# A change to a kernel

A Trainium2 kernel in raw Bass. Each change is traced through the code before it is run; then its result is given, and at the end why.

## The inputs

From the reference program:

~~~python
kernel_name = 'mk_conv_attn_hybrid_d2_conv_nchw128_bec5f7'
~~~

The reference program's inputs, by name, type and shape:

~~~text
x: float32 [32, 128, 32, 32]
L0_conv_weight: float32 [128, 128, 3, 3]
L0_conv_bias: float32 [128]
L1_attn_rx_theta: float32 [8]
L1_attn_ry_theta: float32 [8]
L1_attn_w_comb: float32 [128, 128]
L1_attn_b_comb: float32 [128]
L1_attn_w1: float32 [512, 8]
L1_attn_b1: float32 [512]
L1_attn_w2: float32 [128, 512]
L1_attn_b2: float32 [128]
L1_attn_g1: float32 [128]
L1_attn_beta1: float32 [128]
L1_attn_g2: float32 [128]
L1_attn_beta2: float32 [128]
L1_ffn_router_w: float32 [128, 8]
L1_ffn_router_b: float32 [8]
L1_ffn_expert_w: float32 [8, 128, 128]
L1_ffn_expert_b: float32 [8, 128]
~~~

## The kernel

This version passes the check below. Parts that the changes do not touch are left out, as marked.

~~~python
import math
from contextlib import ExitStack
import numpy as np
import concourse.bass as bass
from concourse import mybir
F32 = mybir.dt.float32
F16 = mybir.dt.float16
BF16 = mybir.dt.bfloat16
I32 = mybir.dt.int32
ALU = mybir.AluOpType
ACT = mybir.ActivationFunctionType
AX = mybir.AxisListType
IMAGES, C, SIDE, TOKENS = 32, 128, 32, 1024
PADDED = SIDE + 2
GROUP_CHANNELS = 4
BLOCKS = TOKENS // 128
HALF = TOKENS // 2
HEADS, D = 16, 8
QUADS = HEADS // 4
FEATURES, HIDDEN, CHUNKS = 8, 512, 4
PARTS = 3
STACK = PARTS * PARTS * FEATURES
EXPERTS, CHOSEN = 8, 2
GROUPS = QUADS * 2 * BLOCKS
PAIRS = 2 * GROUPS
RING = 6
STRIP = 32
SPLIT = 1024.0
SCORE_SCALE = 1.0 / (math.sqrt(D) * SPLIT * SPLIT)
DATA_SCALE = 512.0
WEIGHT_SCALE = 2.0 ** 14
TINY = 1e-30
EXPONENT_BITS = 0x7F800000
PAIR_PRODUCTS = ((0, 0), (0, 1), (1, 0))
ROUND = 1.5 * 2.0 ** 23
TURN_HI = 6.28125
TURN_LO = 2.0 * math.pi - 6.28125
HALF_SINE = (0.7071067781556869, -0.029462767169504807, 0.00036827228376790403,
             -2.1886103953064436e-06, 7.195782692868076e-09)
EPS = 1e-5
FIRST, LAST = -3, IMAGES + 1
OFFSET = {"pre": 3, "conv": 2, "keys": 1, "attend": 0, "finish": -1, "tail": -2}
STEADY_FIRST, STEADY_END, UNROLL, BODIES = 2, IMAGES - 3, 3, 9
# ... lines 44 to 63 left out
JOBS = schedule()
TOGETHER = (1, 3, 5, 7, 9, 17, 19, 25, 27, 29, 32, 34, 50)
IN_PARTS = ("conv", "combine", "project")
CONV_PARTS = ((0, 4, 7, 11, 14, 18, 21, 24, 27), (0, 4, 8, 12, 16, 20, 24, 27))
PROJECT_PARTS = (0, 4, 8, 12, 16)
def is_whole(kind, i, j):
    parts = {"conv": len(CONV_PARTS[i % 2]) - 1, "combine": 2, "project": len(PROJECT_PARTS) - 1}
    return j == parts.get(kind, j + 1) - 1
def banks_in(stages):
    return 1 if "attend" in stages else 4
def numbered(stages):
    out, number = [], 0
    for group, stage, kind, i, j in JOBS:
        if stage in stages:
            out.append((group, stage, kind, i, j, number))
            number += is_whole(kind, i, j)
    return out, number
def stages_of(step):
    if not isinstance(step, int):
        return tuple(OFFSET)
    return tuple(stage for stage, ahead in OFFSET.items() if 0 <= step + ahead < IMAGES)
START = [(-3, ("pre",)), (-2, ("conv",)), (-1, ("keys",)), (-2, ("pre",)), (-1, ("conv",)), (-1, ("pre",))]
SEQUENCE = START + [(step, stages_of(step)) for step in range(LAST + 1)]
def before(step, stages, count):
    if isinstance(step, int):
        return sum(count(of) for _, of in SEQUENCE[:SEQUENCE.index((step, stages))])
    each = count(stages)
    return step * each + (before(STEADY_FIRST, stages, count) - STEADY_FIRST * each)
def conv_hybrid(nc, x, conv_w, conv_b, group_mean, identity, theta, ry, w_comb, b_comb, w1, b1, w2, b2,
                g1, beta1, g2, beta2, router_w, router_b, expert_w, expert_b, earlier, out):
    ctx = ExitStack()
    with ctx:
        def sb(name, shape, dtype=F32):
            return ctx.enter_context(nc.sbuf_tensor(name, shape, dtype))
        def sem(name):
            return ctx.enter_context(nc.semaphore(name))
# ... lines 100 to 149 left out
        key_rows, query_rows = ([nc.dram_tensor(f"{name}_rows{n}", (2 * 128, TOKENS), F16, kind="Internal").ap()
# ... lines 151 to 165 left out
        offset1_bias = sb("offset1_bias", [128, C])
        feature_angle = sb("feature_angle", [128, BLOCKS, FEATURES])
        feature_turns = sb("feature_turns", [128, BLOCKS, FEATURES])
        feature_cos = sb("feature_cos", [128, BLOCKS, FEATURES])
        feature = sb("feature", [128, BLOCKS, FEATURES])
        feature_part = sb("feature_part", [128, PARTS, BLOCKS, FEATURES], BF16)
        feature_stack = sb("feature_stack", [128, BLOCKS, PARTS, PARTS, FEATURES], BF16)
        feature_t = sb("feature_t", [STACK, TOKENS], BF16)
        hidden = sb("hidden", [128, CHUNKS, HALF])
        gated = hidden[:].rearrange("p (n j) t -> p n j t", n=2)
        w_hidden_rest = scratch[0:FEATURES, 0, :].rearrange("p (a f) -> p a f", a=2)
        w_hidden_part = scratch[0:FEATURES, 1:3, :].rearrange("p a f -> p (a f)").bitcast(BF16) \
            [:, 0:PARTS * HIDDEN].rearrange("p (a f) -> p a f", a=PARTS)
        projected = attended
        normed2 = sb("normed2", [128, BLOCKS, C])
        normed3_halves = normed2[:].rearrange("p a c -> p (a c)").bitcast(F16).rearrange("p (v t) -> p v t", v=2)
        x2 = sb("x2", [128, BLOCKS, C])
        normed3, normed3_t = context, context_t
        logits_wide = sb("logits_wide", [128, BLOCKS, STRIP])
# ... lines 185 to 192 left out
        gates_unscaled = sb("gates_unscaled", [128, BLOCKS, EXPERTS])
# ... lines 194 to 198 left out
        mixed = x2
# ... lines 200 to 204 left out
        scores = [ctx.enter_context(nc.psum_tensor(f"scores{n}", [128, 2 * HALF], F32)) for n in range(3)]
        sums_acc = ctx.enter_context(nc.psum_tensor("sums_acc", [128, HALF], F32))
        bank = ctx.enter_context(nc.psum_tensor("bank", [128, HALF], F32))
        def bank_of(stages, number):
            place = number % banks_in(stages)
            return bank[:, :] if place == 0 else scores[(place - 1) // 2][:, (place - 1) % 2 * HALF:((place - 1) % 2 + 1) * HALF]
# ... lines 211 to 216 left out
        job_ready = sem("job_ready")
        job_taken = sem("job_taken")
# ... lines 219 to 230 left out
        normed_ready, normed_biased = sem("normed_ready"), sem("normed_biased")
        angle_ready = sem("angle_ready")
        halves_ready = sem("halves_ready")
        normed1_ready, x1_scaled, x1_bias_ready = sem("normed1_ready"), sem("x1_scaled"), sem("x1_bias_ready")
        normed2_ready, x2_ready = sem("normed2_ready"), sem("x2_ready")
        feature_ready = sem("feature_ready")
        normed3_ready, normed3_split = sem("normed3_ready"), sem("normed3_split")
        below_ready, weight_ready = sem("below_ready"), sem("weight_ready")
        gates_ready, gate_parts_ready = sem("gates_ready"), sem("gate_parts_ready")
        mixed_ready = sem("mixed_ready")
        image_stored = sem("image_stored")
        vector_step = sem("vector_step")
        pool_step = sem("pool_step")
        conv_loads = [(raw_conv, conv_w), (ident[:], identity)]
        expert_loads = [(raw_expert, expert_w)] + \
            [(raw_bias[STRIP * n:STRIP * (n + 1), :], expert_b[0:4 * EXPERTS, 0:4, :].rearrange("r a c -> r (a c)"))
             for n in range(3)]
        loads = [(bias_conv, conv_b.rearrange("c one -> one c").broadcast_to([128, C])),
                 (shift, theta), (ry_angle[:, 0, :], ry), (bias_combine, b_comb),
# ... lines 250 to 254 left out
        FILLS, PREPARED = 8, 3
        MOVES = 4
        def everywhere(row):
            return row[:, :].unsqueeze(1).broadcast_to([128, BLOCKS // 2, row.shape[1]])
        def blocks_of(half):
            return slice(4 * half, 4 * half + 4)
        def job_counter(step, stages):
            jobs, _ = numbered(stages)
            base = before(step, stages, lambda of: numbered(of)[1])
            where = {(kind, i, j): number for _, _, kind, i, j, number in jobs}
            return jobs, base, where
        def wait(engine, semaphore, value):
            if not isinstance(value, int) or value > 0:
                engine.wait_ge(semaphore, value)
        def steps(engine, body):
            first_loop, end_loop = (SEQUENCE.index((step, stages_of(step))) for step in (STEADY_FIRST, STEADY_END))
            for step, stages in SEQUENCE[1:first_loop]:
                body(step, step % UNROLL, stages)
            with engine.Fori(STEADY_FIRST, STEADY_END - BODIES + 1, BODIES) as first:
                for n in range(BODIES):
                    body(first + n, (STEADY_FIRST + n) % UNROLL, tuple(OFFSET))
            for step, stages in SEQUENCE[end_loop:]:
                body(step, step % UNROLL, stages)
        block = ctx.enter_context(nc.Block())
        @block.sync
        def _(sp):
# ... lines 281 to 286 left out
            for pairing in range(PARTS * PARTS):
                sp.dma_start(w_hidden[FEATURES * pairing:FEATURES * (pairing + 1), :],
                             w_hidden_part[:, pairing % PARTS, :]).then_inc(w_hidden_stacked, 16)
            def spill_keys(which):
                for n in range(2):
                    sp.dma_start(key_rows[which].rearrange("(h n s) t -> n h s t", n=2, s=2 * D)[n],
                                 turned[:, which, :]).then_inc(spill_done[which], 16)
                    sp.dma_start(query_rows[which].rearrange("(h n d) t -> n h d t", n=2, d=D)[n],
                                 turned[:, which, :]).then_inc(spill_done[which], 16)
            def move_keys(which):
                for q in range(2):
                    quad = 2 * which + q
                    for tile, rows_of in ((keys, key_rows[which]), (queries, query_rows[which])):
                        sp.dma_start(tile[:, quad, :],
                                     rows_of.rearrange("(n q s) t -> q n s t", q=2, s=STRIP)[q]) \
                            .then_inc(keys_moved[which], 16)
            def step_program(step, phase, stages):
                jobs, base, where = job_counter(step, stages)
                if "tail" in stages:
                    sp.wait_ge(job_taken, base + where["image", 1, 0] + 1)
                    sp.dma_start(out[step + OFFSET["tail"], :, :], image_out[:]).then_inc(image_stored, 16)
                if "attend" in stages:
                    if "tail" not in stages:
                        wait(sp, scores_ready, step * PAIRS)
                    sp.wait_ge(spill_done[1], 16 * MOVES * step + 16 * MOVES)
                    move_keys(1)
                if "conv" in stages and ("pre" in stages or "attend" not in stages):
                    sp.wait_ge(job_taken, base + where["conv", 1, 6] + 1)
                    sp.dma_start(image[:], x[step + OFFSET["pre"], :, :]).then_inc(image_loaded, 16)
                if "keys" in stages:
                    at = step + OFFSET["keys"]
                    sp.wait_ge(job_taken, base + where["key", 0, 0] + 1)
                    spill_keys(0)
                    sp.wait_ge(spill_done[0], 16 * MOVES * at + 16 * MOVES)
                    move_keys(0)
                    sp.wait_ge(job_taken, base + where["key", 1, 0] + 1)
                    spill_keys(1)
# ... lines 324 to 326 left out
        def _(pe):
            pe.wait_ge(conv_loaded, 16 * len(conv_loads))
            pe.wait_ge(filled, FILLS)
            pe.wait_ge(peaks_ready, 1)
            nc.tensor.matmul(bank[0:3, 0:128], peak[:], ident[:], start=True, stop=True).then_inc(peaks_moved, 1)
            pe.wait_ge(peaks_ready, 2)
            nc.tensor.matmul(bank[:, 128:131], ones[:], peak_on_diagonal[:, 0:3], start=True,
                             stop=True).then_inc(peaks_moved, 1)
            pe.wait_ge(weights_split, 1)
            def where_is(group):
                unit = group // 16
                return 2 * (unit // 2) + group // 8 % 2, unit % 2, group % 8
            def score_group(image_at, phase, group):
                quad, half, blk = where_is(group)
                if group % 32 == 0:
                    pe.wait_ge(keys_moved[group // 32], 16 * MOVES * image_at + 16 * MOVES)
                wait(pe, probs_ready, image_at * PAIRS + (2 * group - 1))
                for head in range(4):
                    rows = slice(STRIP * head, STRIP * (head + 1))
# ... lines 346 to 350 left out
                    if head % 2 == 1:
                        last.then_inc(scores_ready, 1)
            def sum_group(image_at, phase, group, scored):
                quad, half, blk = where_is(group)
                unit = group // 16
                if group % 32 == 0:
                    pe.wait_ge(values_ready[group // 32], image_at + 1)
                if group % 16 == 0:
                    wait(pe, sums_saved, image_at * QUADS + unit)
                if not scored:
                    pe.wait_ge(probs_ready, image_at * PAIRS + (2 * group + 2))
                for head in range(4):
                    pair = 2 * phase + 2 * group + head // 2
# ... lines 364 to 367 left out
                if group % 16 == 15:
                    last.then_inc(sums_ready, 1)
            def job(step, stages, base, where, stage, kind, i, j, number):
                at = step + OFFSET[stage]
                to = bank_of(stages, number)
                banks = banks_in(stages)
                def taken(*which):
                    if banks > 1:
                        pe.wait_ge(job_taken, base + where[which] + 1)
                if j == 0 or kind not in IN_PARTS:
                    wait(pe, job_taken, base + max(0, number + 1 - banks))
                if kind == "conv":
                    if j == 0:
                        pe.wait_ge(padded_ready, at + 1)
                    for n in range(CONV_PARTS[i][j], CONV_PARTS[i][j + 1]):
                        tap, (of_weight, of_data) = n // 3, PAIR_PRODUCTS[n % 3]
                        row = i * SIDE // 2 + tap // 3
                        last = nc.tensor.matmul(to[:, :], w_conv[:, of_weight, tap, :],
                                                padded[:, of_data, row:row + SIDE // 2, tap % 3:tap % 3 + SIDE],
                                                start=(n == 0), stop=(n == 26))
                elif kind in ("tokens", "turn_tokens", "image"):
                    if kind == "turn_tokens":
                        pe.wait_ge(normed3_ready, 2 * at + i + 1)
                    elif kind == "tokens":
                        taken("conv", i, len(CONV_PARTS[i]) - 2)
                    else:
                        pe.wait_ge(mixed_ready, BLOCKS * at + 4 * i + 4)
                    source = {"turn_tokens": normed3, "image": mixed}
                    for n in range(4):
                        blk = 4 * i + n
                        piece = layer0[:, 128 * blk:128 * (blk + 1)] if kind == "tokens" else source[kind][:, blk, :]
                        last = nc.tensor.transpose(to[:, 128 * n:128 * (n + 1)], piece, ident[:])
                elif kind == "key":
                    if i == 0:
                        pe.wait_ge(halves_ready, at + 1)
                    for blk in range(BLOCKS):
                        piece = halves[:, HEADS * blk + 8 * i:HEADS * blk + 8 * i + 8, :, :]
                        last = nc.tensor.transpose(to[:, :].bitcast(F16)[:, 128 * blk:128 * (blk + 1)],
                                                   piece.rearrange("p h v d -> p (h v d)"), ident16[:])
                elif kind == "combine":
                    if j == 0:
                        pe.wait_ge(context_turned, 2 * at + i + 1)
                    for n in range(2 * j, 2 * j + 2):
                        last = nc.tensor.matmul(to[:, 128 * n:128 * (n + 1)],
                                                context_t[:, 128 * (4 * i + n):128 * (4 * i + n + 1)],
                                                w_combine[:], start=True, stop=True)
                elif kind == "features":
                    pe.wait_ge(feature_ready, at + 1)
                    for blk in range(BLOCKS):
                        last = nc.tensor.transpose(to[0:STACK, :].bitcast(BF16)[:, 128 * blk:128 * (blk + 1)],
                                                   feature_stack[:, blk, :, :, :].rearrange("p a b f -> p (a b f)"),
                                                   ident_bf16[:])
                elif kind == "turn_gates":
                    pe.wait_ge(gate_parts_ready, at + 1)
                    for half in range(2):
                        last = nc.tensor.transpose(to[0:3 * STRIP, :].bitcast(F16)[:, 128 * half:128 * (half + 1)],
# ... lines 424 to 444 left out
                elif kind == "expert":
                    if i % 4 == 0 and j == 0:
                        pe.wait_ge(normed3_split, 2 * at + (i // 4 + 1))
                    for of_data, of_weight in PAIR_PRODUCTS:
                        last = nc.tensor.matmul(to[:, :], normed3_halves[:, of_data, 128 * i:128 * (i + 1)],
                                                w_expert[:, of_weight, j * HALF:(j + 1) * HALF],
                                                start=(of_data + of_weight == 0), stop=(of_data == 1))
                if is_whole(kind, i, j):
                    last.then_inc(job_ready, 1)
            def step_program(step, phase, stages):
                jobs, base, where = job_counter(step, stages)
                feeds_next = "keys" in stages if "attend" in stages else (step, stages) == START[-1]
                if stages == START[2][1]:
                    pe.wait_ge(weights_loaded, 16 * len(loads))
                    pe.wait_ge(prepared, PREPARED)
                    pe.wait_ge(weights_split, 3)
                    pe.wait_ge(w_hidden_stacked, 16 * PARTS * PARTS)
                def scores_ahead(group):
                    if group + 2 < GROUPS:
                        if "attend" in stages:
                            score_group(step, phase, group + 2)
                        return "attend" in stages
                    if feeds_next:
                        if group + 2 == GROUPS and banks_in(stages) > 1:
                            wait(pe, job_taken, base + numbered(stages)[1])
                        score_group(step + 1, (phase + 1) % UNROLL, group + 2 - GROUPS)
                    return feeds_next
                def sums_of(group, scored):
                    if "attend" in stages:
                        sum_group(step, phase, group, scored)
                def job_behind(group):
                    for at, stage, kind, i, j, number in jobs:
                        if at == group:
                            job(step, stages, base, where, stage, kind, i, j, number)
                for group in range(GROUPS):
                    if group in TOGETHER:
                        sums_of(group, scores_ahead(group))
                        sums_of(group + 1, False)
                        scores_ahead(group + 1)
                        job_behind(group)
                        job_behind(group + 1)
                    elif group - 1 not in TOGETHER:
                        sums_of(group, scores_ahead(group))
                        job_behind(group)
            steps(pe, step_program)
        @block.scalar
        def _(act):
            GATE_GROUP = 42
            for tile, source in loads:
                act.dma_start(tile if isinstance(tile, bass.AP) else tile[:], source).then_inc(weights_loaded, 16)
            def step_program(step, phase, stages):
                for pair in range(PAIRS):
                    if pair == 2 * GATE_GROUP and "finish" in stages:
                        act.wait_ge(below_ready, step + OFFSET["finish"] + 1)
                        nc.scalar.activation(weight[:], below[:], ACT.Exp).then_inc(weight_ready, 1)
                    if "attend" in stages:
                        act.wait_ge(scores_ready, step * PAIRS + (pair + 1))
                        at = 2 * phase + pair
                        nc.scalar.activation(probs[:, at % RING, :], scores[at % 3][:, :], ACT.Exp,
                                             scale=SCORE_SCALE).then_inc(probs_ready, 1)
            steps(act, step_program)
        @block.gpsimd
        def _(pool):
            nc.gpsimd.memset(minus_half[:], -0.5).then_inc(filled, 1)
            nc.gpsimd.memset(eps[:], EPS).then_inc(filled, 1)
            nc.gpsimd.memset(padded[:], 0.0).then_inc(filled, 1)
            nc.gpsimd.memset(w_router[:], 0.0).then_inc(filled, 1)
            nc.gpsimd.memset(extremes[:], 0.0).then_inc(filled, 1)
            nc.gpsimd.memset(ones[:], 1.0).then_inc(filled, 1)
            pool.wait_ge(filled, FILLS)
            done = [0]
            def link(instruction):
                instruction.then_inc(pool_step, 1)
                done[0] += 1
                pool.wait_ge(pool_step, done[0])
            def layer_rstd(layer, at, half):
                blocks = blocks_of(half)
                pool.wait_ge(stats_ready[layer], 2 * at + (half + 1))
                link(nc.gpsimd.tensor_tensor(variance[:, layer, blocks], token_stats[:, layer, blocks, 1],
                                             eps[:, blocks], ALU.add))
                nc.gpsimd.tensor_tensor(rstd[:, layer, blocks], variance[:, layer, blocks], minus_half[:, blocks],
                                        ALU.pow).then_inc(rstd_ready[layer], 1)
            def scale_x1(at, half):
                part = normed1[:, blocks_of(half), :]
                pool.wait_ge(normed1_ready, 2 * at + (half + 1))
                nc.gpsimd.tensor_tensor(part, part, everywhere(gain1), ALU.mult).then_inc(x1_scaled, 1)
                pool.wait_ge(x1_scaled, 2 * at + (half + 1))
                nc.gpsimd.tensor_tensor(x1_bias[:, blocks_of(half), :], part, everywhere(offset1_bias),
                                        ALU.add).then_inc(x1_bias_ready, 1)
            def add_x2(at, phase, half):
                part = normed2[:, blocks_of(half), :]
                pool.wait_ge(normed2_ready, 2 * at + (half + 1))
                link(nc.gpsimd.tensor_tensor(part, part, everywhere(gain2), ALU.mult))
                nc.gpsimd.tensor_tensor(x2[:, blocks_of(half), :], part, tokens[phase][:, blocks_of(half), :],
                                        ALU.add).then_inc(x2_ready, 1)
            def mix(base, where, blk):
                behind = [("expert", blk, 1)] + ([("expert_bias", blk // 4, 0)] if blk < BLOCKS - 1 else [])
                pool.wait_ge(job_taken, base + (max(where[which] for which in behind) + 1))
                pair = gated[:, blk % 2, :, :]
                link(nc.gpsimd.tensor_tensor(pair[:, 0, :], pair[:, 0, :], pair[:, 1, :], ALU.add))
                link(nc.gpsimd.tensor_tensor(pair[:, 0, 0:256], pair[:, 0, 0:256], pair[:, 0, 256:512], ALU.add))
                link(nc.gpsimd.tensor_tensor(pair[:, 0, 0:128], pair[:, 0, 0:128], pair[:, 0, 128:256], ALU.add))
                nc.gpsimd.tensor_tensor(mixed[:, blk, :], mixed[:, blk, :], pair[:, 0, 0:128],
                                        ALU.add).then_inc(mixed_ready, 1)
            def make_angle(at, phase, half):
                blocks = blocks_of(half)
                pool.wait_ge(normed_ready, 2 * at + (half + 1))
                nc.gpsimd.tensor_tensor(angle[:, blocks, :], normed[phase][:, blocks, :], everywhere(shift),
                                        ALU.add).then_inc(angle_ready, 1)
            def bias_residuals(at, phase, half):
                blocks = blocks_of(half)
                pool.wait_ge(angle_ready, 2 * at + (half + 1))
                nc.gpsimd.tensor_tensor(normed[phase][:, blocks, :], normed[phase][:, blocks, :],
                                        everywhere(bias_combine), ALU.add).then_inc(normed_biased, 1)
                link(nc.gpsimd.tensor_tensor(tokens[phase][:, blocks, :], tokens[phase][:, blocks, :],
                                             everywhere(offset2), ALU.add))
            def step_program(step, phase, stages):
                jobs, base, where = job_counter(step, stages)
                done[0] = 0
                finish, keyed, conv, pre = (step + OFFSET[stage] for stage in ("finish", "keys", "conv", "pre"))
                finish_phase, keyed_phase = ((phase + OFFSET[stage]) % UNROLL for stage in ("finish", "keys"))
                if "tail" in stages:
                    mix(base, where, 7)
                if "finish" in stages:
                    scale_x1(finish, 0)
                    layer_rstd(1, finish, 1)
                    scale_x1(finish, 1)
                if "keys" in stages:
                    if "finish" in stages:
                        pool.wait_ge(feature_ready, finish + 1)
                    make_angle(keyed, keyed_phase, 0)
                    make_angle(keyed, keyed_phase, 1)
                    bias_residuals(keyed, keyed_phase, 0)
                    bias_residuals(keyed, keyed_phase, 1)
                if "finish" in stages:
                    layer_rstd(2, finish, 0)
                    add_x2(finish, finish_phase, 0)
                    layer_rstd(2, finish, 1)
                    layer_rstd(3, finish, 0)
                    add_x2(finish, finish_phase, 1)
                    layer_rstd(3, finish, 1)
                if "finish" in stages:
                    mix(base, where, 0)
                if "conv" in stages:
                    layer_rstd(0, conv, 0)
                if "finish" in stages:
                    mix(base, where, 1)
                if "conv" in stages:
                    layer_rstd(0, conv, 1)
                if "finish" in stages:
                    mix(base, where, 2)
                    mix(base, where, 3)
                if "attend" in stages:
                    layer_rstd(1, step, 0)
                if "pre" in stages:
                    pool.wait_ge(group_stats_ready, pre + 1)
                    link(nc.gpsimd.tensor_tensor(group_rstd[:, 0:1], group_stats[:, 1, 0:1], eps[:, 0:1], ALU.add))
                    nc.gpsimd.tensor_tensor(group_rstd[:, 1:2], group_rstd[:, 0:1], minus_half[:, 0:1],
                                            ALU.pow).then_inc(group_rstd_ready, 1)
                if "finish" in stages:
                    for blk in range(4, 7):
                        mix(base, where, blk)
                pool.sem_clear(pool_step)
            step_program(START[0][0], START[0][0] % UNROLL, START[0][1])
            pool.wait_ge(weights_loaded, 16 * len(loads))
            pool.wait_ge(prepared, PREPARED)
            pool.wait_ge(w_hidden_stacked, 16 * PARTS * PARTS)
            steps(pool, step_program)
        @block.vector
        def _(dve):
            done = [0]
            def link(instruction):
                instruction.then_inc(vector_step, 1)
                done[0] += 1
                dve.wait_ge(vector_step, done[0])
            def reduce_angle(w, turn):
                link(nc.vector.tensor_scalar(turn, w, 1.0 / (2.0 * math.pi), ROUND, ALU.mult, ALU.add))
                link(nc.vector.tensor_scalar(turn, turn, ROUND, None, ALU.subtract))
                link(nc.vector.scalar_tensor_tensor(w, turn, -TURN_HI, w, ALU.mult, ALU.add))
                return nc.vector.scalar_tensor_tensor(w, turn, -TURN_LO, w, ALU.mult, ALU.add)
            def half_sine(w, square, to):
                link(nc.vector.tensor_tensor(square, w, w, ALU.mult))
                link(nc.vector.tensor_scalar(to, square, HALF_SINE[-1], None, ALU.mult))
                for coefficient in HALF_SINE[-2:0:-1]:
                    link(nc.vector.scalar_tensor_tensor(to, to, coefficient, square, ALU.add, ALU.mult))
            def from_half_sine(w, square, to):
                link(nc.vector.scalar_tensor_tensor(w, to, HALF_SINE[0], w, ALU.add, ALU.mult))
                link(nc.vector.tensor_tensor(square, w, w, ALU.mult))
                return nc.vector.tensor_scalar(to, square, -1.0, 1.0, ALU.mult, ALU.add)
            def split(whole, parts, rest):
                link(nc.vector.tensor_copy(parts[0], whole))
                link(nc.vector.tensor_tensor(rest, whole, parts[0], ALU.subtract))
                link(nc.vector.tensor_copy(parts[1], rest))
                link(nc.vector.tensor_tensor(rest, rest, parts[1], ALU.subtract))
                return nc.vector.tensor_copy(parts[2], rest)
            def channel_moments(at, part):
                if part == 0:
                    dve.wait_ge(image_loaded, 16 * at + 16)
                    link(nc.vector.bn_stats(pixel_stats[:, 0, :], image[:, 0:HALF]))
                else:
                    link(nc.vector.bn_stats(pixel_stats[:, 1, :], image[:, HALF:TOKENS]))
                    link(nc.vector.bn_aggr(channel_stats[:], pixel_stats[:].rearrange("p a s -> p (a s)")))
# ... lines 647 to 668 left out
            def normalise_image(at, part):
                by_row = layer0[:].rearrange("p (r c) -> p r c", c=SIDE)
                high, low = (padded[:, n, 1:SIDE + 1, 1:SIDE + 1] for n in range(2))
                if part == 0:
                    dve.wait_ge(group_rstd_ready, at + 1)
                    link(nc.vector.tensor_scalar(layer0[:], image[:], group_stats[:, 0, 0:1], group_rstd[:, 1:2],
                                                 ALU.subtract, ALU.mult))
                elif part == 1:
                    link(nc.vector.tensor_scalar(high, by_row, DATA_SCALE, None, ALU.mult))
                else:
                    nc.vector.scalar_tensor_tensor(low, by_row, DATA_SCALE, high, ALU.mult,
                                                   ALU.subtract).then_inc(padded_ready, 1)
            def token_moments(layer, source, blocks, ends_half):
                for blk in blocks:
                    last = nc.vector.bn_stats(block_stats[:, layer, blk, :], source[:, blk, :])
                link(last)
                for blk in blocks:
                    last = nc.vector.bn_aggr(token_stats[:, layer, blk, :], block_stats[:, layer, blk, :])
                if ends_half:
                    last.then_inc(stats_ready[layer], 1)
            def normalise(layer, at, half, source, target, quarters=range(4)):
                dve.wait_ge(rstd_ready[layer], 2 * at + (half + 1))
                for blk in range(4 * half + quarters.start, 4 * half + quarters.stop):
                    last = nc.vector.tensor_scalar(target[:, blk, :], source[:, blk, :], token_stats[:, layer, blk, 0:1],
                                                   rstd[:, layer, blk:blk + 1], ALU.subtract, ALU.mult)
                return last
            def feature_cosines(at):
                dve.wait_ge(x1_scaled, 2 * at + 2)
                link(nc.vector.tensor_tensor(feature_angle[:], normed1[:, :, 0:FEATURES],
                                             offset1[:, 0:FEATURES].unsqueeze(1).broadcast_to([128, BLOCKS, FEATURES]),
                                             ALU.add))
                link(reduce_angle(feature_angle[:], feature_turns[:]))
                half_sine(feature_angle[:], feature_turns[:], feature_cos[:])
                link(from_half_sine(feature_angle[:], feature_turns[:], feature_cos[:]))
            def stack_features():
                link(nc.vector.tensor_tensor(feature[:], feature_cos[:],
                                             ry_angle[:, 2, :].unsqueeze(1).broadcast_to([128, BLOCKS, FEATURES]), ALU.mult))
                link(split(feature[:], [feature_part[:, n, :, :] for n in range(PARTS)], feature_turns[:]))
                for n in range(PARTS):
                    last = nc.vector.tensor_copy(
                        feature_stack[:, :, n, :, :],
                        feature_part[:, n, :, :].unsqueeze(2).broadcast_to([128, BLOCKS, PARTS, FEATURES]))
                last.then_inc(feature_ready, 1)
# ... lines 712 to 734 left out
            def cosine_products(first, end):
                by_head = scratch[:, 2, :].rearrange("p (h d) -> p h d", d=D)
                cos = [by_head[:, :, d] for d in range(D)]
                for d in range(first, end):
                    if d == 1:
                        nc.vector.tensor_tensor(product[:, :, 0], cos[1], cos[2], ALU.mult)
                        link(nc.vector.tensor_tensor(product[:, :, 1], cos[0], cos[1], ALU.mult))
                    else:
                        if d + 1 < D:
                            nc.vector.tensor_tensor(product[:, :, 0], product[:, :, 0], cos[d + 1], ALU.mult)
                        link(nc.vector.tensor_tensor(product[:, :, d], product[:, :, d - 1], cos[d], ALU.mult))
            def split_products(part):
                if part == 0:
                    link(nc.vector.tensor_scalar(halves[:, :, 0, :], product[:], SPLIT, None, ALU.mult))
                else:
                    nc.vector.scalar_tensor_tensor(halves[:, :, 1, :], product[:], SPLIT, halves[:, :, 0, :],
                                                   ALU.mult, ALU.subtract).then_inc(halves_ready, 1)
            def place_values(which, summed, units):
                wait(dve, sums_ready, QUADS * summed + units)
                by_block = product[:].rearrange("p (a h) d -> p a h d", a=BLOCKS)
                for q in range(2):
                    heads = slice(8 * which + q, 8 * which + 8, 2)
                    last = nc.vector.tensor_copy(values[:, :, heads, q * (D + 1):q * (D + 1) + D],
                                                 by_block[:, :, heads, :])
                last.then_inc(values_ready[which], 1)
# ... lines 760 to 778 left out
            def weigh_experts(at):
                dve.wait_ge(weight_ready, at + 1)
                link(nc.vector.scalar_tensor_tensor(chosen[:], rank[:], float(CHOSEN), weight[:], ALU.is_lt, ALU.mult))
                link(nc.vector.tensor_reduce(chosen_sum[:], chosen[:], axis=AX.X, op=ALU.add))
                link(nc.vector.reciprocal(chosen_inv[:], chosen_sum[:]))
                nc.vector.tensor_tensor(gates[:], chosen[:], chosen_inv[:].unsqueeze(2).broadcast_to(gate_shape),
                                        ALU.mult).then_inc(gates_ready, 1)
            def split_gates():
                by_half = gates[:].rearrange("p (h a) e -> p h (a e)", h=2)
                link(nc.vector.tensor_scalar(gate_parts[:, :, 0:3:2, :],
                                             by_half.unsqueeze(2).broadcast_to([128, 2, 2, 4 * EXPERTS]),
                                             DATA_SCALE, None, ALU.mult))
                nc.vector.scalar_tensor_tensor(gate_parts[:, :, 1, :], by_half, DATA_SCALE, gate_parts[:, :, 0, :],
                                               ALU.mult, ALU.subtract).then_inc(gate_parts_ready, 1)
            def unscale_gates(at):
                dve.wait_ge(gates_ready, at + 1)
                link(nc.vector.tensor_scalar(gates_unscaled[:], gates[:], unscale[:, 1:2], None, ALU.mult))
            def split_normed3(half):
                columns = slice(half * HALF, (half + 1) * HALF)
                high, low = (normed3_halves[:, n, columns] for n in range(2))
                link(nc.vector.tensor_scalar(high, normed3_t[:, columns], DATA_SCALE, None, ALU.mult))
                nc.vector.scalar_tensor_tensor(low, normed3_t[:, columns], DATA_SCALE, high, ALU.mult,
                                               ALU.subtract).then_inc(normed3_split, 1)
            def columns_of(half):
                return slice(half * HALF, (half + 1) * HALF)
            def save_sums(at, unit):
                which, half = unit // 2, unit % 2
                dve.wait_ge(sums_ready, QUADS * at + (unit + 1))
                nc.vector.transpose(sums[:, which, columns_of(half)], sums_acc[:, :]).then_inc(sums_saved, 1)
            def divide_sums(at, unit):
                which, half = unit // 2, unit % 2
                dve.wait_ge(sums_saved, QUADS * at + (unit + 1))
                by_square = sums[:, which, columns_of(half)].rearrange("p (b s) -> p b s", s=STRIP)
                inverse = weight_inv[:, unit % 2, :, :]
                link(nc.vector.reciprocal(inverse, by_square[:, :, D:2 * (D + 1):D + 1]))
                link(nc.vector.tensor_tensor(
                    context[:].rearrange("p a c -> p (a c)")[:, columns_of(half)]
                    .rearrange("p (b w q d) -> p w b q d", w=2, q=2, d=D)[:, which],
                    by_square[:, :, 0:2 * (D + 1)].rearrange("p b (q e) -> p b q e", q=2)[:, :, :, 0:D],
                    inverse.unsqueeze(3).broadcast_to([128, 16, 2, D]), ALU.mult))
            def turn_context(half):
                nc.vector.transpose(context_t[:, columns_of(half)],
                                    context[:].rearrange("p a c -> p (a c)")[:, columns_of(half)]).then_inc(context_turned, 1)
            def take(step, phase, stages, base, stage, kind, i, j, number):
# ... lines 823 to 827 left out
                columns = slice(i * HALF, (i + 1) * HALF)
                def taken(instruction):
                    instruction.then_inc(job_taken, 1)
                def before_that(semaphore, value):
                    wait(dve, semaphore, value)
                if kind == "key":
                    before_that(spill_done[i], 16 * MOVES * at)
                elif kind == "image" and i == 0:
                    before_that(image_stored, 16 * at)
                elif kind == "combine" and i == 0:
                    before_that(normed_biased, 2 * at + 2)
                elif kind == "project":
                    before_that(x1_bias_ready, 2 * at + (i + 1))
                elif kind == "expert" and j == 0:
                    before_that(mixed_ready, BLOCKS * at + (i - 1))
                dve.wait_ge(job_ready, base + (number + 1))
                if kind == "conv":
                    taken(nc.vector.scalar_tensor_tensor(layer0[:, columns], frm[:, :], unscale[:, 0:1],
                                                         image[:, columns], ALU.mult, ALU.add))
                elif kind == "tokens":
                    taken(nc.vector.tensor_tensor(tokens[kept][:, blocks, :], by_token, everywhere(bias_conv), ALU.add))
                elif kind == "key":
                    taken(nc.vector.tensor_copy(turned[:, i, :], frm[:, :].bitcast(F16)))
                elif kind == "combine":
# ... lines 852 to 861 left out
                elif kind == "route":
                    taken(nc.vector.transpose(logits_wide[:].rearrange("p a e -> p (a e)"), frm[:, 0:BLOCKS * STRIP]))
                elif kind == "turn_gates":
                    taken(nc.vector.tensor_copy(gates_t[:].rearrange("p h t -> p (h t)"),
                                                frm[0:3 * STRIP, :].bitcast(F16)[:, 0:256]))
                elif kind == "expert_bias":
                    taken(nc.vector.scalar_tensor_tensor(mixed[:, blocks, :], by_token, unscale[:, 2:3], x2[:, blocks, :],
                                                         ALU.mult, ALU.add))
                elif kind == "expert":
                    taken(nc.vector.tensor_tensor(
                        gated[:, i % 2, j, :].rearrange("p (a c) -> p a c", a=4), by_token,
                        gates_unscaled[:, i, 4 * j:4 * j + 4].unsqueeze(2).broadcast_to([128, 4, C]), ALU.mult))
                elif kind == "image":
                    taken(nc.vector.tensor_copy(image_out[:, columns], frm[:, :]))
            def step_program(step, phase, stages):
                jobs, base, where = job_counter(step, stages)
                done[0] = 0
                pre, conv, keyed, finish = (step + OFFSET[stage] for stage in ("pre", "conv", "keys", "finish"))
                kept, keyed_kept = ((phase + OFFSET[stage]) % UNROLL for stage in ("conv", "keys"))
                def made(*which):
                    dve.wait_ge(job_taken, base + (where[which] + 1))
                for group in range(GROUPS):
                    if "attend" in stages:
# ... lines 885 to 902 left out
                    if "finish" in stages:
# ... lines 904 to 921 left out
                        if group in (28, 29):
                            if group == 28:
                                dve.wait_ge(x2_ready, 2 * finish + 1)
                            token_moments(3, x2, range(2 * group - 56, 2 * group - 54), group == 29)
                        if group == 29:
# ... lines 927 to 932 left out
                        if group == 34:
                            dve.wait_ge(x2_ready, 2 * finish + 2)
                            token_moments(3, x2, range(4, 8), True)
                        if group == 36:
# ... lines 937 to 1019 left out
            def split_weight(n, raw, parts):
                link(nc.vector.tensor_scalar(parts[:, 0, :], raw, weight_scale[:, n:n + 1], None, ALU.mult))
                nc.vector.scalar_tensor_tensor(parts[:, 1, :], raw, weight_scale[:, n:n + 1], parts[:, 0, :],
                                               ALU.mult, ALU.subtract).then_inc(weights_split, 1)
# ... lines 1024 to 1046 left out
def kernel(x, L0_conv_weight, L0_conv_bias, L1_attn_rx_theta, L1_attn_ry_theta, L1_attn_w_comb, L1_attn_b_comb,
# ... lines 1048 to 1051 left out
    def rows(row, times=1):
        return np.tile(np.asarray(row)[None, :], (128, times))
    bias_blocks = np.zeros((BLOCKS, EXPERTS, BLOCKS, C), np.float32)
    for blk in range(BLOCKS):
        bias_blocks[blk, :, blk, :] = np.asarray(L1_ffn_expert_b)
    laid_out = {
# ... lines 1058 to 1079 left out
        "earlier": np.tile(np.tril(np.ones((EXPERTS, EXPERTS), np.float32), -1)[None], (128, 1, 1)),
# ... lines 1081 to 1083 left out
    for name, array in laid_out.items():
        array = np.ascontiguousarray(array)
        arrays[f"in_{name}"] = array
        args.append(nc.dram_tensor(f"in_{name}", array.shape, mybir.dt.from_np(array.dtype), kind="ExternalInput").ap())
    out = nc.dram_tensor("out_image", (IMAGES, C, TOKENS), F32, kind="ExternalOutput").ap()
# ... lines 1089 to 1092 left out
~~~

## The check

Each version is built for the chip and then run in the instruction-level simulator with its race detector on. The run must end, and the outputs must be finite and agree with the reference within bounds. A version can fail by a data race, a semaphore race, a deadlock, NaN or inf, wrong values, a read of memory that it has not written, or a refusal by the build. The simulator fills memory that was never written with NaN and refuses most reads of bytes that still belong to an earlier tile.

## Change 1, to the kernel above

~~~diff
--- before.py
+++ after.py
@@ -172,7 +172,6 @@
         feature_stack = sb("feature_stack", [128, BLOCKS, PARTS, PARTS, FEATURES], BF16)
         feature_t = sb("feature_t", [STACK, TOKENS], BF16)
         hidden = sb("hidden", [128, CHUNKS, HALF])
-        gated = hidden[:].rearrange("p (n j) t -> p n j t", n=2)
         w_hidden_rest = scratch[0:FEATURES, 0, :].rearrange("p (a f) -> p a f", a=2)
         w_hidden_part = scratch[0:FEATURES, 1:3, :].rearrange("p a f -> p (a f)").bitcast(BF16) \
             [:, 0:PARTS * HIDDEN].rearrange("p (a f) -> p a f", a=PARTS)
@@ -237,7 +236,6 @@
         normed3_ready, normed3_split = sem("normed3_ready"), sem("normed3_split")
         below_ready, weight_ready = sem("below_ready"), sem("weight_ready")
         gates_ready, gate_parts_ready = sem("gates_ready"), sem("gate_parts_ready")
-        mixed_ready = sem("mixed_ready")
         image_stored = sem("image_stored")
         vector_step = sem("vector_step")
         pool_step = sem("pool_step")
@@ -391,7 +389,7 @@
                     elif kind == "tokens":
                         taken("conv", i, len(CONV_PARTS[i]) - 2)
                     else:
-                        pe.wait_ge(mixed_ready, BLOCKS * at + 4 * i + 4)
+                        taken("expert", 4 * i + 3, 1)
                     source = {"turn_tokens": normed3, "image": mixed}
                     for n in range(4):
                         blk = 4 * i + n
@@ -537,15 +535,6 @@
                 link(nc.gpsimd.tensor_tensor(part, part, everywhere(gain2), ALU.mult))
                 nc.gpsimd.tensor_tensor(x2[:, blocks_of(half), :], part, tokens[phase][:, blocks_of(half), :],
                                         ALU.add).then_inc(x2_ready, 1)
-            def mix(base, where, blk):
-                behind = [("expert", blk, 1)] + ([("expert_bias", blk // 4, 0)] if blk < BLOCKS - 1 else [])
-                pool.wait_ge(job_taken, base + (max(where[which] for which in behind) + 1))
-                pair = gated[:, blk % 2, :, :]
-                link(nc.gpsimd.tensor_tensor(pair[:, 0, :], pair[:, 0, :], pair[:, 1, :], ALU.add))
-                link(nc.gpsimd.tensor_tensor(pair[:, 0, 0:256], pair[:, 0, 0:256], pair[:, 0, 256:512], ALU.add))
-                link(nc.gpsimd.tensor_tensor(pair[:, 0, 0:128], pair[:, 0, 0:128], pair[:, 0, 128:256], ALU.add))
-                nc.gpsimd.tensor_tensor(mixed[:, blk, :], mixed[:, blk, :], pair[:, 0, 0:128],
-                                        ALU.add).then_inc(mixed_ready, 1)
             def make_angle(at, phase, half):
                 blocks = blocks_of(half)
                 pool.wait_ge(normed_ready, 2 * at + (half + 1))
@@ -563,8 +552,6 @@
                 done[0] = 0
                 finish, keyed, conv, pre = (step + OFFSET[stage] for stage in ("finish", "keys", "conv", "pre"))
                 finish_phase, keyed_phase = ((phase + OFFSET[stage]) % UNROLL for stage in ("finish", "keys"))
-                if "tail" in stages:
-                    mix(base, where, 7)
                 if "finish" in stages:
                     scale_x1(finish, 0)
                     layer_rstd(1, finish, 1)
@@ -583,17 +570,9 @@
                     layer_rstd(3, finish, 0)
                     add_x2(finish, finish_phase, 1)
                     layer_rstd(3, finish, 1)
-                if "finish" in stages:
-                    mix(base, where, 0)
                 if "conv" in stages:
                     layer_rstd(0, conv, 0)
-                if "finish" in stages:
-                    mix(base, where, 1)
-                if "conv" in stages:
                     layer_rstd(0, conv, 1)
-                if "finish" in stages:
-                    mix(base, where, 2)
-                    mix(base, where, 3)
                 if "attend" in stages:
                     layer_rstd(1, step, 0)
                 if "pre" in stages:
@@ -601,9 +580,6 @@
                     link(nc.gpsimd.tensor_tensor(group_rstd[:, 0:1], group_stats[:, 1, 0:1], eps[:, 0:1], ALU.add))
                     nc.gpsimd.tensor_tensor(group_rstd[:, 1:2], group_rstd[:, 0:1], minus_half[:, 0:1],
                                             ALU.pow).then_inc(group_rstd_ready, 1)
-                if "finish" in stages:
-                    for blk in range(4, 7):
-                        mix(base, where, blk)
                 pool.sem_clear(pool_step)
             step_program(START[0][0], START[0][0] % UNROLL, START[0][1])
             pool.wait_ge(weights_loaded, 16 * len(loads))
@@ -838,8 +814,8 @@
                     before_that(normed_biased, 2 * at + 2)
                 elif kind == "project":
                     before_that(x1_bias_ready, 2 * at + (i + 1))
-                elif kind == "expert" and j == 0:
-                    before_that(mixed_ready, BLOCKS * at + (i - 1))
+                if kind in ("expert", "expert_bias"):
+                    dve.wait_ge(job_taken, base + number)
                 dve.wait_ge(job_ready, base + (number + 1))
                 if kind == "conv":
                     taken(nc.vector.scalar_tensor_tensor(layer0[:, columns], frm[:, :], unscale[:, 0:1],
@@ -868,9 +844,13 @@
                     taken(nc.vector.scalar_tensor_tensor(mixed[:, blocks, :], by_token, unscale[:, 2:3], x2[:, blocks, :],
                                                          ALU.mult, ALU.add))
                 elif kind == "expert":
-                    taken(nc.vector.tensor_tensor(
-                        gated[:, i % 2, j, :].rearrange("p (a c) -> p a c", a=4), by_token,
-                        gates_unscaled[:, i, 4 * j:4 * j + 4].unsqueeze(2).broadcast_to([128, 4, C]), ALU.mult))
+                    for e in range(4 * j, 4 * j + 4):
+                        last = nc.vector.scalar_tensor_tensor(mixed[:, i, :], by_token[:, e - 4 * j, :],
+                                                              gates_unscaled[:, i, e:e + 1], mixed[:, i, :],
+                                                              ALU.mult, ALU.add)
+                        if e < 4 * j + 3:
+                            link(last)
+                    taken(last)
                 elif kind == "image":
                     taken(nc.vector.tensor_copy(image_out[:, columns], frm[:, :]))
             def step_program(step, phase, stages):
~~~

### Trace

1. Hunks in order.
 - `gated`, a view of `hidden`, is deleted.
 - Semaphore `mixed_ready` is deleted.
 - The PE `image` job changes its wait from `mixed_ready` to `taken("expert", 4 * i + 3, 1)` on `job_taken`.
 - Pool loses `mix` and its eight calls: block 7 in the tail, blocks 0 to 6 in finish. `layer_rstd(0, conv, 0)` and `(…, 1)` become neighbours.
 - In `take`, the `mixed_ready` wait becomes `dve.wait_ge(job_taken, base + number)` for `expert` and `expert_bias`.
 - The `expert` take becomes four `scalar_tensor_tensor` instructions accumulating into `mixed[:, i, :]`, three of them linked on `vector_step`, the last one taken.

2. Arithmetic. The old path put gate × product into `gated`, summed eight experts by a tree on Pool and added the sum to `mixed`. The new path does `mixed = by_token[:, e - 4*j, :] * gate_e + mixed`. For j=0, e runs 0..3 and the index runs 0..3; for j=1, e runs 4..7 and the index again runs 0..3. The scalar `gates_unscaled[:, i, e:e + 1]` is [128, 1] and covers the same columns as the old `4 * j:4 * j + 4`. All eight experts are added once; only the fp32 summation order differs.

3. Does an `expert` job before `expert_bias` lose its sum? `mixed = x2`, and the bias take computes `by_token * unscale + x2[:, blocks, :]` into `mixed[:, blocks, :]`. That reads whatever the experts have already added, so the additions commute in either order. The sum survives both orders.

4. Operand legality. `by_token` is a PSUM view; the old line used it as [128, 4, C], so one index gives [128, 128]. `mixed` and the scalar are fp32 in SBUF. The Trainium skill's PSUM page allows one PSUM tensor input per VectorE instruction and excludes pointer scalars from the count; here in0 alone is PSUM. Output and in1 are the same bytes with the same pattern, so there is no shifted overlap.

5. Read after write on VectorE. The Trainium skill's VectorE page says the drain does not make a same-engine read-after-write safe, so each step needs a wait. Inside a job, e = 4j, 4j+1 and 4j+2 go through `link`, which increments `vector_step` and waits for `done[0]`; the fourth is `taken`. Between jobs, `dve.wait_ge(job_taken, base + number)` requires all earlier jobs to be taken. For expert (0,0) with number n, jobs up to n−1 have incremented; for (0,1), number n+1, the wait includes (0,0)'s last instruction. A middle trip, (3,1) after (3,0), has the same form. If the bias falls between two experts, it has the same wait. In the loop, `base` is an expression, but `job_taken` counts on with it. Does this wait deadlock? All `job_taken` increments shown come from earlier takes on this same engine, so it is always eventually met.

6. `link` inside `take`: `done[0] = 0` is set at the start of DVE's `step_program`, and each call adds one increment and one wait. Each added increment is waited for immediately, so none is outstanding at the step's end. The line clearing `vector_step` lies in the part left out; no guess is made about it.

7. Bank reuse. Three instructions read the bank before the one that increments `job_taken`; each is waited for by its link before the next issues. PE's `wait(pe, job_taken, base + max(0, number + 1 - banks))` therefore frees the bank only after all four reads: with one bank it needs `base + number`, and with four banks it needs the job four earlier. PE cannot refill early.

8. PE read of `mixed`. With attend, banks is 1, `taken` does nothing, and `image` is not in `IN_PARTS`, so PE waits for `base + number`: every earlier job, including all earlier steps, is taken. Each expert's final write is the one carrying the increment, so blocks 4i..4i+3 are complete if their jobs precede the image. Without attend (steps 32 and 33) `taken` looks up `where["expert", 4 * i + 3, 1]`. For i=1 this is expert 7, and old `mix(base, where, 7)` under `"tail"`, which also runs at step 33 with tail as its only stage, shows that key exists there. For i=0 it is expert 3, in finish by the old calls.

9. Question: is `image` 0 a finish job? If it were a tail job, step 33 would lack `("expert", 3, 1)` and the lookup would raise while building. If it is in finish, after expert 3, the key exists and `base` is the right step's. `schedule` is left out, so the stage of that job is not visible. The printed line `before_that(image_stored, 16 * at)` fits either stage. This stays the open risk.

10. Did Pool lose an ordering it needs? `scale_x1` still waits for `normed1_ready`; `make_angle` for `feature_ready` and `normed_ready`; `layer_rstd` for `stats_ready[layer]`; `group_rstd` for `group_stats_ready`. The two adjacent `layer_rstd(0, …)` calls write different `blocks`, and each `variance` write is linked before its `pow`. `pool_step` still has every increment waited for before its clear.

11. Next image's `add_x2` over `x2`: it waits for `normed2_ready`, incremented by DVE. DVE's image takes wait for `job_ready` from the PE transposes, which waited for the expert writes. The exact group of DVE's `normalise` 2 is in left-out lines; the removed `mix` never ordered Pool behind the PE transposes, so that ordering has no part removed.

12. First use of x2 by an expert: DVE itself waits for `x2_ready` at `2 * finish + 1` and, at group 34, `2 * finish + 2`, before `token_moments(3, …)`. Expert products need `normed3_split`, which follows from those moments, so `x2` was both written and read for layer 3 before the in-place add. `gates_unscaled` is written under `link` by `unscale_gates`; the next image's overwrite is on the same engine, after linked reads and, for the last read of each job, which is only `taken`, after later waits that cover its `job_taken` increment.

13. `hidden` no longer holds `gated`, which only removes hazards. No printed line after the change names `gated`, `mix` or `mixed_ready`.

14. Weighing. The riskiest new access is the repeated in-place accumulation into `mixed` on VectorE, closed by `link(last)` and `dve.wait_ge(job_taken, base + number)`. The image read is closed by the `job_taken` waits. The one place not settled is the stage of image 0 in the unseen schedule, where a missing key would stop the build. The forecast is a pass.

Verdict before the run: it passes the check (chance of passing: 73 in 100).

### Result

The version passed the check. It also gave the right result on a Trainium2 chip.

## Why change 1 passed

A near version failed with a data race:

~~~text
RaceCondition: Single-core race (core 0)
READ(x2) without proper synchronization with prior op WRITE(x2) which is DVE instruction #9258, but this READ is only synchronized with DVE instructions through #9257.
[cut]
~~~

From that version to this one:

~~~diff
--- before.py
+++ after.py
@@ -815,4 +815,6 @@
                 elif kind == "project":
                     before_that(x1_bias_ready, 2 * at + (i + 1))
+                if kind in ("expert", "expert_bias"):
+                    dve.wait_ge(job_taken, base + number)
                 dve.wait_ge(job_ready, base + (number + 1))
                 if kind == "conv":
~~~

The easiest place to break is the repeated update `mixed[:, i, :]`, because `mixed = x2` is now both read and written by every expert instruction. Inside a job `link(last)` makes each instruction wait for the one before. The fourth goes to `taken(last)`, which increments `job_taken` with no wait behind it. The next job on the same block starts by reading those bytes, and so does an expert job after `expert_bias`. In steps with attend there is one bank, so PE's `wait(pe, job_taken, base + max(0, number + 1 - banks))` and the take's wait on `job_ready` already order them through PE. At step 32, which has finish but no attend, there are four banks and PE waits only for the job four earlier; there the only printed line that orders them is `dve.wait_ge(job_taken, base + number)`.

The near version lacks exactly that line and its `if`. Its message says a READ of `x2` is not ordered with DVE write #9258 but only with DVE instructions through #9257. Likely #9257 is the third, linked instruction of an expert job, #9258 the fourth, and the reader the next job's first; the message does not name the reader. The deciding rule is the Trainium skill's VectorE page: the drain does not make a same-engine read-after-write safe. The message agrees. In the old kernel the experts wrote `gated`, and Pool added to `mixed` with a link before each dependent add.

The trace in hindsight. The forecast was right. Step 5 decided it: links inside a job, the `job_taken` wait between jobs.

Step 11 is false where it says "the removed `mix` never ordered Pool behind the PE transposes". `mix(base, where, 7)` opened the next step's tail waiting on a `job_taken` count above all jobs of the step before, image 0 among them, and DVE takes that job only after PE's `job_ready`. What remains includes `normed2_ready`, whose increment is in left-out lines; the passing run shows no race there.

Step 9's doubt is settled: at step 33 only tail runs, and the build found `("expert", 3, 1)` wherever image 0 asked for it, so image 0 is not a tail job. Steps 6, 9, 11 and 12 touch left-out lines.

To carry over. When a reduction is moved onto VectorE as in-place accumulation split over several jobs, check that the last instruction of each job, not only those linked inside it, is waited for before the next job reads the same bytes. For each removed function, list the orderings its waits gave later writers.
